# A change to a kernel

A Trainium2 kernel in raw Bass. Each change is traced through the code before it is run; then its result is given, and at the end why.

## The inputs

From the reference program:

~~~python
kernel_name = 'mk_vit_tower_d2_tok_img1024_r4_12b890'
~~~

The reference program's inputs, by name, type and shape:

~~~text
x: float32 [64, 3, 96, 96]
L0_tok_W: float32 [256, 768]
L0_tok_b: float32 [256]
L0_tok_cls_token: float32 [1, 1, 256]
L0_tok_pos_enc: float32 [1, 37, 256]
L0_attn_Wqkv: float32 [256, 768]
L0_attn_bqkv: float32 [768]
L0_attn_Wout: float32 [256, 256]
L0_attn_bout: float32 [256]
L0_attn_rel_emb: float32 [257, 16]
L0_ffn_sg: float32 [704, 256]
L0_ffn_su: float32 [704, 256]
L0_ffn_sd: float32 [256, 704]
L0_ffn_rg: float32 [7, 704, 256]
L0_ffn_ru: float32 [7, 704, 256]
L0_ffn_rd: float32 [7, 256, 704]
L0_ffn_wr: float32 [7, 256]
L0_ffn_rb: float32 [7]
L1_attn_Wq: float32 [256, 256]
L1_attn_Wk: float32 [256, 256]
L1_attn_Wv: float32 [256, 256]
L1_attn_Wo: float32 [256, 256]
L1_attn_bo: float32 [256]
L1_ffn_w_gate: int32 [768, 256]
L1_ffn_w_up: int32 [768, 256]
L1_ffn_w_down: int32 [256, 768]
~~~

## The kernel

This version passes the check below. Parts that the changes do not touch are left out, as marked.

~~~python
from collections import namedtuple
from contextlib import ExitStack
import concourse.bass as bass
import numpy as np
from concourse import mybir
ALU = mybir.AluOpType
ACT = mybir.ActivationFunctionType
# ... lines 8 to 13 stand in the diff
T = (SIDE // PATCH) ** 2 + 1
D = 256
DK = D // P
PK = CHANNELS * PATCH * PATCH // P
EK = PK + 1
ADDED = T + 2
TOKENS = IMAGES * T
GI = 8
GROUPS = IMAGES // GI
N = GI * T
PAIRS = GI // 2
W2 = 2 * T
PITCH = 64
NPAD = (GI - 1) * T + PITCH
HEADS = 16
HD = D // HEADS
HG = P // HD
HP = HEADS // 2
EXPERTS = 7
I0, I1 = 704, 768
SCALE1 = 1.0 / 127.0
EPS = 1e-5
BIG = 3.0e38
XW = D + 1
REGION = TOKENS + P
TILES = (2 * TOKENS + EXPERTS * (P - 1)) // P
SPARE = TILES - 2 * TOKENS // P
KT_MAX = -(-TOKENS // P)
# ... lines 42 to 47 stand in the diff
def vit_kernel(nc, xT, onehot, embW, embAdd, consts, qkv0, qkvb0, wo0, wob0, bias0, qkv1, wo1, wob1,
               gu0, dn0, ew, rT, rb, gu1, dn1, xs, ys, out):
    with ExitStack() as ctx:
        def sb(name, shape, dt=F32):
            return ctx.enter_context(nc.sbuf_tensor(name, shape, dt))
        def sem(name):
            return ctx.enter_context(nc.semaphore(name))
        ps = ctx.enter_context(nc.psum_tensor("ps", [P, 8, 512], F32))
        h = sb("h", [P, DK, TOKENS])
        cst = sb("cst", [P, CONST.width])
        ident, mean_w, ones = CONST.of(cst, "ident"), CONST.of(cst, "mean"), CONST.of(cst, "ones")
        before = CONST.of(cst, "before")[0:W2]
        headmask, prio = CONST.of(cst, "headmask"), CONST.of(cst, "prio")
# ... lines 61 to 101 stand in the diff
        cen = sb("cen", [P, DK, N])
        squ = sb("squ", [P, DK, N])
        lnv = sb("lnv", [P, N])
        rsd = sb("rsd", [P, N])
        xn = [sb(f"xn{b}", [P, DK, N]) for b in range(2)]
        vts = sb("vts", [P, PAIRS * 2 * XW])
        VT = vts[:, 0:DK * GI * 2 * PITCH].rearrange("p (c i a k) -> p c i a k", c=DK, i=GI, a=2)
# ... lines 109 to 111 left out
        Vb = [sb(f"Vb{b}", [P, 2, HP, 2 * HD]) for b in range(2)]
        mx = [sb(f"mx{b}", [P, HEADS]) for b in range(2)]
        sm = [sb(f"sm{b}", [P, HEADS]) for b in range(2)]
        rs = [sb(f"rs{b}", [P, HEADS]) for b in range(2)]
        shared = sb("shared", [P, EW])
        gu0_w = shared[:, 0:DK * 2 * I0].rearrange("p (c n) -> p c n", c=DK)
        dn0_w = shared[:, DK * 2 * I0:EW].rearrange("p (j n) -> p j n", j=6)
# ... lines 119 to 126 left out
        Hd = [sb(f"Hd{b}", [P, N]) for b in range(2)]
# ... lines 128 to 134 left out
        slots_f = sb("slots_f", [W2, 2, GROUPS, PAIRS])
        slots = sb("slots", [W2, 2, GROUPS, PAIRS], U32)
        slot_g = [sb(f"slot_g{b}", [W2, 2, PAIRS], U32) for b in range(2)]
        ends = sb("ends", [1, EXPERTS], I32)
        zero_x = sb("zero_x", [P, XW])
        table = sb("table", [1, 2, TILES], I32)
# ... lines 141 to 162 stand in the diff
        LOOPED = (GROUPS - 2) // 2
        def over_tiles(eng, step):
# ... lines 165 to 175 left out
        def over_body(eng, l, step):
            first, body, last = ORDERS[l]
# ... lines 178 to 183 left out
        def _(sp):
# ... lines 185 to 203 left out
            sp.wait_ge(s_scat, 128 * GROUPS)
            sp.wait_ge(s_pad, 16 * EXPERTS)
            sp.wait_ge(s_junk, 16 * SPARE)
            sp.wait_ge(s_table, 1)
            def load(t, b):
                row = sp.value_load(table[0:1, 1, bass.ds(t, 1)], min_val=0, max_val=ROWS - P)
                sp.dma_start(xt[b][:], xs[bass.ds(row, P), :]).then_inc(s_xt[b], 16)
            load(0, 0)
            load(1, 1)
            with sp.Fori(0, (TILES - 3) // 2) as i:
                for b in range(2):
                    sp.wait_ge(E.hd, FREE + 4 * i + 2 * b + 2)
                    load(2 * i + b + 2, b)
# ... lines 217 to 224 stand in the diff
                sp.wait_ge(F[1].y, FREE + 2 * g + 2)
                sp.dma_start(out[:, :, group(g)], h[:, :, group(g)]).then_inc(s_out, 16)
            sp.wait_ge(s_out, 16 * GROUPS)
        @block.gpsimd
        def _(pool):
            def km(a, l, n, p, b):
                pool.wait_ge(a.S_mm, n + 1)
                for c in range(DK):
                    src = KT[:, c, p * W2:(p + 1) * W2].unsqueeze(1).to_broadcast([P, HG, W2])
                    ins = pool.tensor_tensor(Km[p % 2][:, c], src, headmask.unsqueeze(2).to_broadcast([P, HG, W2]),
                                             ALU.mult)
                ins.then_inc(a.km, 1)
            def norm(s, g, b):
# ... lines 238 to 248 stand in the diff
                first, body, last = ORDERS[l]
                def step(g, b, X, more):
                    km(a, l, 4 * g + 2, 2, b)
                    km(a, l, 4 * g + 3, 3, b)
                    if more:
# ... lines 254 to 259 stand in the diff
                more = l == 1
                step(0, 0, first, more)
                with pool.Fori(0, (GROUPS - 4) // 2) as i:
                    for k in (1, 2):
                        step(2 * i + k, k % 2, body, more)
                step(GROUPS - 3, 1, body, more)
                step(GROUPS - 2, 0, body, False)
                step(GROUPS - 1, 1, last, False)
            def scatter(s, g, b):
                pool.wait_ge(s.r, RCHAIN * (g + 1))
                pool.wait_ge(s.rowA, FREE + g + 1)
                pool.wait_ge(s.rowB, FREE + g + 1)
                pool.sem_inc(s_turn, 1)
                for p in range(PAIRS):
                    for k in range(2):
                        pool.indirect_dma_start(xs, bass.IndirectOffsetOnAxis(slot[b][:, k, p:p + 1], 0),
                                                rows_x[b][:, p, k, :], None).then_inc(s_scat, 16)
# ... lines 277 to 289 stand in the diff
                over_groups(pool, step)
            def stores():
                pool.sem_inc(E.stored, FREE)
                def store(t, b):
# ... lines 294 to 296 left out
                    pool.sem_inc(E.stored, 1)
# ... lines 298 to 314 left out
            pool.memset(zero_t[:], 0.0).then_inc(s_zero, 1)
            pool.memset(QT[:, :, N:], 0.0).then_inc(s_zero, 1)
            pool.memset(vts[:], 0.0).then_inc(s_zero, 1)
            for b in range(2):
                pool.memset(Pr[b], 0.0).then_inc(s_zero, 1)
                pool.memset(Vb[b][:], 0.0).then_inc(s_zero, 1)
                pool.memset(On[b], 0.0).then_inc(s_zero, 1)
            pool.memset(bias[0][:], 0.0).then_inc(s_zero, 1)
            pool.memset(bias[1][:], 0.0).then_inc(s_zero, 1)
            pool.wait_ge(s_bias, 32)
            for l in range(2):
                for q in (0, PITCH):
                    tab = bias[l][q:q + T]
# ... lines 328 to 333 stand in the diff
            pool.memset(vts[:], 0.0)
            stores()
            pool.sem_inc(C.slot, FREE)
            pool.wait_ge(C.slots, 1)
            gather(0, 0)
            gather(1, 1)
            attention(1)
            ffn(1)
# ... lines 342 to 349 stand in the diff
            act.dma_start(r_w[:], rT).then_inc(s_rw, 16)
            act.dma_start(r_b[:], rb).then_inc(s_rw, 16)
            act.dma_start(gu0_w, gu0).then_inc(s_shw, 16)
            act.dma_start(dn0_w, dn0).then_inc(s_shw, 16)
            act.wait_ge(s_zero, 13)
            for q in (0, PITCH):
                act.dma_start(bias[0][q:q + T], bias0).then_inc(s_bias, 16)
            act.sem_inc(emb_cp, FREE)
            with act.Fori(0, GROUPS // 2) as i:
                for b in range(2):
                    g = 2 * i + b
                    act.wait_ge(emb_mm, FREE + g + 1)
                    act.activation(h[:, :, group(g)], ps[:, 2 * b:2 * b + 2, 0:N], ACT.Copy).then_inc(emb_cp, 1)
            def squares(s, g):
                act.wait_ge(s.cen, FREE + g + 1)
                act.activation(squ[:], cen[:], ACT.Square).then_inc(s.squ, 1)
            def deviation(s, g, bk):
                act.wait_ge(s.var_mm, g + 1)
# ... lines 368 to 377 stand in the diff
                    if k < 2 * DK:
                        dst, src = (QT, KT)[k // DK][:, k % DK, 0:N], ps[:, bk, 0:N]
                    else:
                        dst = VT[:, k % DK, :, :, 0:T]
                        src = ps[:, bk, 0:N].rearrange("p (i t) -> p i t", t=T).unsqueeze(2).to_broadcast([P, GI, 2, T])
                    act.activation(dst, src, ACT.Identity,
                                   bias=qkv_b[:, k:k + 1] if l == 0 else zero_t[:]).then_inc(a.proj, 1)
                def exps(n, p):
                    act.wait_ge(a.sc, FREE + n + 1)
                    act.wait_ge(a.PT_mm, n + 1)
                    act.wait_ge(a.sum, n + 1)
                    act.activation(Pr[p % 2][:, :, 0:T], Sc[p % 2], ACT.Exp).then_inc(a.ex, 1)
                def probs_t(n, p):
                    act.wait_ge(a.PT_mm, FREE + n + 1)
                    act.wait_ge(a.O_mm, n + 1)
                    src = ps[:, 4:6, :].rearrange("p b (h i q) -> p (b h) i q", h=HP // 2, i=2)[:, :, :, 0:T]
                    act.activation(PTs[p % 2], src, ACT.Copy).then_inc(a.PTs, 1)
# ... lines 395 to 402 stand in the diff
                    for half in range(2):
                        rows = slice(half * PITCH, half * PITCH + PITCH)
                        cols = slice(half * HD, half * HD + HD)
                        src = ps[rows, bk, :].rearrange("p (r w) -> p r w", w=2 * HD)[:, :, cols]
                        dst = Vb[p % 2][rows].rearrange("p i h w -> p (i h) w")[:, :, cols]
                        ins = act.activation(dst, src, ACT.Copy)
# ... lines 409 to 419 stand in the diff
                exps(0, 0)
                def step(g, b, X, turn):
                    n = 4 * g
                    values(n + 1, 1, X.bank("V1"))
# ... lines 424 to 429 left out
                    values(n + 2, 2, X.bank("V2"))
                    probs_t(n + 1, 1)
                    if not X.last:
# ... lines 433 to 443 stand in the diff
                            project(g + 1, 1 - b, k, X.bank(f"proj{k}"))
                    probs_t(n + 3, 3)
                    if not X.last:
                        for k in (4, 5):
                            project(g + 1, 1 - b, k, X.bank(f"proj{k}"))
                    out_t(n + 2, 2, X.bank("OT2"))
                    if not X.last:
                        values(n + 4, 0, X.bank("V0n"))
# ... lines 452 to 493 stand in the diff
                s = E
                for buf_free in (s.ht,):
                    act.sem_inc(buf_free, FREE)
                def gate(t, half):
                    act.wait_ge(s.gu_mm, 2 * t + half + 1)
                    act.activation(Sgt[:, half * IH:(half + 1) * IH], ps[:, half, 0:IH], ACT.Silu).then_inc(s.sg, 1)
                def hidden_t(t):
# ... lines 501 to 503 left out
                    act.activation(HTs[0:I0 - 5 * P, 5], ps[0:I0 - 5 * P, 5, P:2 * P], ACT.Copy).then_inc(s.ht, 1)
# ... lines 505 to 518 left out
        def _(dve):
            def centre(s, g, bk):
                dve.wait_ge(s.mean_mm, g + 1)
                dve.tensor_tensor(cen[:], h[:, :, group(g)], ps[:, bk, 0:N].unsqueeze(1).to_broadcast([P, DK, N]),
# ... lines 523 to 529 stand in the diff
                    dve.wait_ge(a.S_mm, FREE + n + 1)
                    dve.wait_ge(a.ex, n + 1)
                    src = ps[:, 2 * b:2 * b + 2, :].rearrange("p b (h k) -> p (b h) k", k=PITCH)[:, :, 0:T]
                    dve.scalar_tensor_tensor(out=Sb[b], in0=src, scalar=HD ** -0.5, in1=bias[l][:],
                                             op0=ALU.mult, op1=ALU.add).then_inc(a.sb, 1)
                    dve.wait_ge(a.sb, FREE + n + 1)
                    dve.tensor_reduce(mx[b][:], Sb[b], AX_X, ALU.max).then_inc(a.mx, 1)
                    dve.wait_ge(a.mx, FREE + n + 1)
                    dve.tensor_tensor(Sc[b], Sb[b], mx[b][:].unsqueeze(2).to_broadcast([P, HEADS, T]),
                                      ALU.subtract).then_inc(a.sc, 1)
                def sums(n, p):
                    b = p % 2
                    dve.wait_ge(a.ex, FREE + n + 1)
                    dve.tensor_reduce(sm[b][:], Pr[b][:, :, 0:T], AX_X, ALU.add).then_inc(a.sum, 1)
                    dve.wait_ge(a.sum, FREE + n + 1)
                    dve.reciprocal(rs[b][:], sm[b][:]).then_inc(a.rs, 1)
                def normalise(n, p, bk):
                    b = p % 2
                    dve.wait_ge(a.O_mm, FREE + n + 1)
                    dve.wait_ge(a.rs, FREE + n + 1)
                    dve.wait_ge(a.OT_mm, n + 1)
                    for i in range(2):
                        r = slice(i * PITCH, i * PITCH + T)
                        ins = dve.tensor_tensor(On[b][r].rearrange("p (h d) -> p h d", d=HD),
# ... lines 554 to 559 stand in the diff
                    dve.scalar_tensor_tensor(out=hm, in0=ps[:, bk, 0:N], scalar=out_b[l][:, m:m + 1], in1=hm,
                                             op0=ALU.add, op1=ALU.add).then_inc(a.res, 1)
                def add_routed(g, c, bk):
# ... lines 563 to 568 stand in the diff
                    add_routed(0, 1, 7)
                centre(a, 0, 6)
                softmax_in(0, 0)
                def step(g, b, X, turn):
                    n = 4 * g
                    if l == 1 and not X.last:
                        add_routed(g + 1, 0, X.bank("comb0"))
                        add_routed(g + 1, 1, X.bank("comb1"))
# ... lines 577 to 582 stand in the diff
                    normalise(n, 0, X.bank("O0"))
                    softmax_in(n + 2, 2)
                    if not X.first:
# ... lines 586 to 613 stand in the diff
                def t(i):
                    return rt[R, i].rearrange("p (a e) -> p a e", e=EXPERTS)
                def c(i):
                    return rt[R, i, 0:PAIRS]
                def wide(i):
                    return c(i).unsqueeze(2).to_broadcast([W2, PAIRS, EXPERTS])
                def linker(base):
                    done[0] = 0
                    def link(ins):
                        ins.then_inc(s.r, 1)
                        done[0] += 1
                        dve.wait_ge(s.r, base + done[0])
# ... lines 626 to 665 left out
                def table_of_tiles():
# ... lines 667 to 681 left out
                    used, tri = cut(at_a, 0, EXPERTS, KT_MAX), cut(at_a, 136, EXPERTS, EXPERTS)
# ... lines 683 to 705 left out
                    at = slots_f[:].rearrange("p k g a -> p (k g a)")
# ... lines 707 to 713 left out
                    dve.tensor_tensor(slots[:].rearrange("p k g a -> p (k g a)"), at_b[R, 0:n], at, ALU.add)\
                        .then_inc(C.slots, 1)
                    yield
                def add_y(g):
                    dve.wait_ge(s.dn_mm, FREE + 6 * g + 6)
                    for m in range(DK):
                        hm = h[:, m, group(g)]
                        dve.tensor_tensor(hm, hm, ps[:, 4 + m, 0:N], ALU.add).then_inc(s.y, 1)
                centre(s, 0, 6)
# ... lines 723 to 729 stand in the diff
                        if l == 0 and last and j < TABLE_PIECES:
                            next(pieces)
# ... lines 732 to 737 left out
            def routed():
                s = E
                for buf_free in (s.xt, s.hd, s.y):
                    dve.sem_inc(buf_free, FREE)
# ... lines 742 to 744 left out
                def gate(t, b, half):
                    dve.wait_ge(s.sg, 2 * t + half + 1)
                    cols = slice(half * IH, (half + 1) * IH)
# ... lines 748 to 774 left out
            dve.wait_ge(s_tab, 4)
# ... lines 776 to 778 left out
            dve.wait_ge(A[0].res, FREE + 2 * GROUPS)
            ffn(0)
            routed()
            dve.wait_ge(F[0].y, FREE + 2 * GROUPS)
            attention(1)
            dve.wait_ge(A[1].res, FREE + 2 * GROUPS)
            ffn(1)
        @block.tensor
# ... lines 787 to 792 stand in the diff
                for b in range(2):
                    g = 2 * i + b
                    pe.wait_ge(s_x[b], 16 * i + 16)
                    pe.wait_ge(emb_cp, g + 1)
                    for m in range(DK):
                        o = ps[:, 2 * b + m, 0:N]
                        cols = slice(m * P, m * P + P)
# ... lines 800 to 814 left out
            def attention(l):
# ... lines 816 to 818 left out
                def read_out(name, g):
# ... lines 820 to 823 left out
                    elif kind == "O":
                        pe.wait_ge(a.On, FREE + n + 1)
                    elif kind == "OT":
                        pe.wait_ge(a.OTs, FREE + n + 1)
                    elif kind == "comb":
                        pe.wait_ge(C.h, 2 * (g + 1) + k + 1)
                    elif kind == "mean":
                        pe.wait_ge(a.cen, FREE + g + 2)
                    elif kind == "var":
                        pe.wait_ge(a.lnv, FREE + g + 2)
                    elif kind == "proj":
                        pe.wait_ge(a.proj, FREE + 6 * (g + 1) + k + 1)
# ... lines 836 to 844 stand in the diff
                    pe.wait_ge(a.sb, n + 1)
                    for c in range(DK):
                        for i in range(2):
                            o = ps[i * PITCH:(i + 1) * PITCH, 2 * (p % 2) + c, :].rearrange("p (h k) -> p h k", k=PITCH)
                            q0 = (2 * p + i) * T
                            ins = mm(o[:, :, 0:T], QT[:, c, q0:q0 + PITCH], Km[p % 2][:, c, :, i * T:(i + 1) * T])
                    ins.then_inc(a.S_mm, 1)
                def values(n, p, b, bk):
                    for i in range(2):
                        for c in range(DK):
                            src = VT[:, c, 2 * p + i].rearrange("p a k -> p (a k)")
# ... lines 856 to 864 left out
                def outputs(n, p, bk):
                    pe.wait_ge(a.PTs, FREE + n + 1)
                    pe.wait_ge(a.Vb, FREE + n + 1)
# ... lines 868 to 872 left out
                def outputs_t(n, p, bk):
                    pe.wait_ge(a.On, FREE + n + 1)
                    for c in range(DK):
                        ins = pe.transpose(ps[:, bk, c * P:(c + 1) * P], On[p % 2][:, c * P:(c + 1) * P], ident)
                    ins.then_inc(a.OT_mm, 1)
# ... lines 878 to 884 stand in the diff
                    for p in range(PAIRS):
                        for k in range(2):
                            ins = mm(ps[:, bk, p * W2:(p + 1) * W2], yg[b][:, p, k, c * P:(c + 1) * P],
                                     ident[0:W2, 0:W2], k == 0, k == 1)
                    ins.then_inc((C.mm0, C.mm1)[c], 1)
                if l == 1:
                    pe.sem_inc(C.mm0, FREE)
                    pe.sem_inc(C.mm1, FREE)
                    for c in range(DK):
                        routed_out(0, 0, 0, c, 6 + c)
# ... lines 895 to 900 stand in the diff
                    elif k == 1:
                        pe.wait_ge(a.lnv, FREE + 1)
                    else:
                        pe.wait_ge(a.proj, FREE + k - 1)
                    project(0, 0, k, 6 + k % 2)
                scores(0, 0, 0)
                pe.wait_ge(a.proj, FREE + 6)
                values(0, 0, 0, 7)
                def step(g, b, X, turn):
                    n = 4 * g
                    def at(name, do, *args):
# ... lines 912 to 955 left out
                    if not X.last:
                        scores(n + 4, 0, 1 - b)
                        pe.wait_ge(a.proj, FREE + 6 * g + 12)
                        at("V0n", values, n + 4, 0, 1 - b)
                    else:
                        at("O3", outputs, n + 3, 3)
                        at("OT3", outputs_t, n + 3, 3)
# ... lines 963 to 988 stand in the diff
                        pe.wait_ge(s.xn, FREE + g + 1)
                        pe.wait_ge(s.cen, FREE + g + 1)
                        for p in range(PAIRS):
                            for c in range(DK):
                                ins = mm(ps[0:W2, 6, p * EXPERTS:(p + 1) * EXPERTS], xn[b][:, c, p * W2:(p + 1) * W2],
                                         r_w[:, c], c == 0, c == DK - 1)
                        ins.then_inc(s.lg_mm, 1)
# ... lines 996 to 1003 left out
                def counts(g):
                    if l == 0:
# ... lines 1006 to 1015 left out
                        ins.then_inc(s.cnt_mm, 1)
                mean(s, 0, 6)
                variance(s, 0, 7)
                logits(0, 0)
                if l == 0:
# ... lines 1021 to 1031 stand in the diff
                            pe.wait_ge(s.rowA, FREE + g + 1)
                            token_rows(g, b, 1)
                        if j == 2 and not last:
                            if l == 0:
                                pe.wait_ge(s.r, RCHAIN * (g + 1))
                            mean(s, g + 1, 6)
                        if j == 4 and not last:
                            if l == 0:
# ... lines 1040 to 1052 stand in the diff
                def tile_in(t, b, turn):
                    pe.wait_ge(s_xt[b], 16 * turn + 16)
                    pe.wait_ge(s.xt, FREE + t)
# ... lines 1056 to 1058 left out
                def gate_up_half(t, b, half, w):
                    pe.wait_ge(s.xt, FREE + t + 1)
                    pe.wait_ge(s.hd, FREE + 2 * t + half - 1)
                    for u in range(2):
                        for c in range(DK):
                            at = c * 2 * I0 + u * I0 + half * IH
# ... lines 1065 to 1105 left out
            pe.wait_ge(s_attw, 16 * 5)
            pe.wait_ge(s_zero, 13)
            pe.wait_ge(emb_cp, FREE + GROUPS)
            attention(0)
# ... lines 1110 to 1127 stand in the diff
class Packed:
    def __init__(self, **widths):
        self.at, self.width = {}, 0
        for name, w in widths.items():
            self.at[name] = (self.width, w)
# ... lines 1133 to 1138 left out
class Turn:
# ... lines 1140 to 1142 left out
        self.first, self.last = last_two[0] is None, "out0" in self.order
    @staticmethod
    def parts(name):
# ... lines 1146 to 1149 left out
    def bank(self, name):
        return 6 + self.order.index(name) % 2
# ... lines 1152 to 1157 left out
ORDERS = [(Turn(merge + _FIRST, (None, "V0n")), Turn(merge + _BODY, ("OT2", "V0n")), Turn(_LAST, ("OT2", "V0n")))
          for merge in ("", "comb0 comb1 ")]
_INS = "xT onehot embW embAdd consts qkv0 qkvb0 wo0 wob0 bias0 qkv1 wo1 wob1 gu0 dn0 ew rT rb gu1 dn1".split()
def kernel(**inputs):
# ... lines 1162 to 1165 left out
    def rows(w):
        return w.reshape(-1, P, w.shape[1]).transpose(1, 0, 2)
    def cols(b):
# ... lines 1169 to 1174 left out
    at = np.arange(N)
# ... lines 1176 to 1190 left out
    def gate_up(g, u):
        parts = [w[a:a + P] for a in range(0, g.shape[0], P) for w in (g, u)]
        return rows(np.concatenate(parts, axis=0).T)
    def down(d):
        w = d.T
        pad = -w.shape[0] % P
        return rows(np.concatenate([w, np.zeros((pad, D), w.dtype)], axis=0))
# ... lines 1198 to 1226 left out
    args = [nc.dram_tensor(k, a.shape, mybir.dt.from_np(a.dtype), kind="ExternalInput").ap() for k, a in arrays.items()]
# ... lines 1228 to 1234 left out
~~~

## The check

Each version is built for the chip and then run in the instruction-level simulator with its race detector on. The run must end, and the outputs must be finite and agree with the reference within bounds. A version can fail by a data race, a semaphore race, a deadlock, NaN or inf, wrong values, a read of memory that it has not written, or a refusal by the build. The simulator fills memory that was never written with NaN and refuses most reads of bytes that still belong to an earlier tile.

## Change 1, to the kernel above

~~~diff
--- before.py
+++ after.py
@@ -8,6 +8,7 @@
 F32 = mybir.dt.float32
 I32 = mybir.dt.int32
 U32 = mybir.dt.uint32
+F32R = mybir.dt.float32r
 AX_X = mybir.AxisListType.X
 P = 128
 IMAGES, CHANNELS, SIDE, PATCH = 64, 3, 96, 16
@@ -42,6 +43,7 @@
 ROWS = EXPERTS * REGION + SPARE * P
 EW = DK * 2 * I0 + 6 * D
 IH = I0 // 2
+ALL = slice(None)
 FREE = 2
 def hidden_chunks(width):
     return [min(P, width - a) for a in range(0, width, P)]
@@ -61,41 +63,42 @@
         region0 = CONST.of(cst, "region0")
         eps_t = sb("eps_t", [P, 1])
         zero_t = sb("zero_t", [P, 1])
+        arena_at = -(-nc.sbuf_base // 32) * 32
         arena = sb("arena", [P, EXPERTS * EW])
         used = [0]
-        def carve(*shape, rows=P, dt=F32):
-            n = int(np.prod(shape))
-            flat = arena[0:rows, used[0]:used[0] + n]
-            used[0] += n
+        def carve(name, *shape, rows=P, dt=F32):
+            t = nc.alloc_sbuf_tensor_at(name, [rows, *shape], dt, offset=arena_at + 4 * used[0])
+            used[0] += -(-int(np.prod(shape)) // 8) * 8
             assert used[0] <= EXPERTS * EW
-            flat = flat if dt == F32 else flat.bitcast(dt)
-            names = "abcd"[:len(shape)]
-            return flat.rearrange(f"p ({' '.join(names)}) -> p {' '.join(names)}",
-                                  **{k: w for k, w in zip(names[1:], shape[1:])})
-        KT = carve(DK, N)
-        Km = [carve(DK, HG, W2) for b in range(2)]
-        Sb = [carve(HEADS, T) for b in range(2)]
+            return t[:]
+        def halves(name, *shape):
+            return [carve(f"{name}_{part}", *shape, dt=F32R) for part in ("hi", "lo")]
+        KT = carve("KT", DK, N)
+        Km = [carve(f"Km{b}", DK, HG, W2) for b in range(2)]
+        Sb = [carve(f"Sb{b}", HEADS, T) for b in range(2)]
         Sc = Sb
-        PTs = [carve(HP, 2, T) for b in range(2)]
-        OTs = carve(DK, N)
-        QT = carve(DK, NPAD)
-        On = [carve(D) for b in range(2)]
+        PTs = [carve(f"PTs{b}", HP, 2, T) for b in range(2)]
+        OTs = halves("OTs", DK, N)
+        xa = halves("xa", DK, N)
+        QT = carve("QT", DK, NPAD)
+        On = [carve(f"On{b}", D) for b in range(2)]
+        qkv_w, out_w = carve("qkv_w", DK, 3 * D), carve("out_w", DK, D)
+        qkv_p, out_p = halves("qkv_p", DK, 3 * D), halves("out_p", DK, D)
         both = used[0]
-        emb_w = carve(PK, D)
-        emb_a = carve(D, rows=ADDED)
-        one_s = carve(N, rows=ADDED)
-        x_in = carve(2, PK, N)
-        qkv_w, out_w = [carve(DK, 3 * D)], [carve(DK, D)]
+        emb_w = carve("emb_w", PK, D)
+        emb_a = carve("emb_a", D, rows=ADDED)
+        one_s = carve("one_s", N, rows=ADDED)
+        x_in = carve("x_in", 2, PK, N)
         used[0] = both
-        qkv_w.append(carve(DK, 3 * D))
-        out_w.append(carve(DK, D))
-        gu1_at = used[0]
-        gu1_i = carve(DK, 2 * I1, dt=I32)
-        dn1_i = carve(6, D, dt=I32)
-        used[0] = gu1_at
-        gu1_w = carve(DK, 2 * I1)
-        dn1_w = carve(6, D)
-        yg = [carve(PAIRS, 2, D, rows=W2) for b in range(2)]
+        gu1_i = carve("gu1_i", DK, 2 * I1, dt=I32)
+        dn1_i = carve("dn1_i", 6, D, dt=I32)
+        merge = used[0]
+        yg = [carve(f"yg{b}", PAIRS, 2, D, rows=W2) for b in range(2)]
+        used[0] = merge
+        gu1_p, dn1_p = halves("gu1_p", DK, 2 * I1), halves("dn1_p", 6, D)
+        used[0] = 0
+        xf1 = [halves(f"xf1_{b}", DK, N) for b in range(2)]
+        Hf1 = [halves(f"Hf1_{b}", N) for b in range(2)]
         qkv_b = sb("qkv_b", [P, 3 * DK])
         out_b = [sb(f"out_b{l}", [P, DK]) for l in range(2)]
         bias = [sb(f"bias{l}", [P, HEADS, T]) for l in range(2)]
@@ -141,22 +144,24 @@
         s_cst, s_embw, s_out = sem("s_cst"), sem("s_embw"), sem("s_out")
         s_x = [sem("s_x0"), sem("s_x1")]
         s_attw, s_bias, s_rw, s_w1 = sem("s_attw"), sem("s_bias"), sem("s_rw"), sem("s_w1")
-        s_shw, s_exw, s_attw1 = sem("s_shw"), sem("s_exw"), sem("s_attw1")
+        s_shw, s_exw = sem("s_shw"), sem("s_exw")
         s_scat, s_junk, s_pad, s_table, s_t = sem("s_scat"), sem("s_junk"), sem("s_pad"), sem("s_table"), sem("s_t")
         s_ends = sem("s_ends")
+        s_upper, s_lower = sem("s_upper"), sem("s_lower")
         s_xt, s_yt = [sem("s_xt0"), sem("s_xt1")], sem("s_yt")
         s_turn = sem("s_turn")
         s_gat = [sem("s_gat0"), sem("s_gat1")]
-        s_zero, s_tab, s_deq = sem("s_zero"), sem("s_tab"), sem("s_deq")
+        s_zero, s_tab = sem("s_zero"), sem("s_tab")
         emb_mm, emb_cp = sem("emb_mm"), sem("emb_cp")
         def group(g, w=N):
             return bass.ds(g * N, w)
         def counted(names, prefix):
             return namedtuple("Semaphores", names)(*[sem(prefix + n) for n in names.split()])
         A = [counted("mean_mm var_mm proj_mm S_mm PT_mm V_mm O_mm OT_mm out_mm "
-                     "cen squ lnv rsd xn proj km sb mx sc ex sum rs PTs Vb On OTs res", f"a{l}_") for l in range(2)]
-        F = [counted("mean_mm var_mm lg_mm cnt_mm rowA_mm rowB_mm gu_mm dn_mm cen squ lnv rsd xn sent lg rowA rowB "
-                     "sg hd y r r_ex", f"f{l}_") for l in range(2)]
+                     "cen squ lnv rsd xn xh xl proj km sb mx sc ex sum rs PTs Vb On OTh OTs res", f"a{l}_") for l in range(2)]
+        ffn_sems = "mean_mm var_mm gu_mm dn_mm cen squ lnv rsd xn xh xl sg hd hh hl y"
+        routing_sems = " lg_mm cnt_mm rowA_mm rowB_mm sent lg rowA rowB r r_ex"
+        F = [counted(ffn_sems + routing_sems, "f0_"), counted(ffn_sems, "f1_")]
         E = counted("xt_mm gu_mm ht_mm y_mm xt sg hd ht y stored", "e_")
         C = counted("mm0 mm1 slots slot h", "c_")
         block = ctx.enter_context(nc.Block())
@@ -217,8 +222,8 @@
             sp.wait_ge(E.hd, FREE + 2 * TILES - 4)
             load(TILES - 1, 0)
             sp.wait_ge(E.y_mm, TILES)
-            sp.dma_start(qkv_w[1], qkv1).then_inc(s_attw1, 16)
-            sp.dma_start(out_w[1], wo1).then_inc(s_attw1, 16)
+            sp.dma_start(qkv_w, qkv1).then_inc(s_attw, 16)
+            sp.dma_start(out_w, wo1).then_inc(s_attw, 16)
             sp.dma_start(gu1_i, gu1).then_inc(s_w1, 16)
             sp.dma_start(dn1_i, dn1).then_inc(s_w1, 16)
             with sp.Fori(0, GROUPS) as g:
@@ -238,11 +243,18 @@
                 pool.wait_ge(s.rsd, FREE + g + 1)
                 pool.tensor_tensor(xn[b][:], cen[:], rsd[:].unsqueeze(1).to_broadcast([P, DK, N]),
                                    ALU.mult).then_inc(s.xn, 1)
+            def lower_x(s, g, b, x):
+                pool.wait_ge(s.xh, g + 1)
+                pool.tensor_tensor(x[1], xn[b][:], x[0].bitcast(F32), ALU.subtract).then_inc(s.xl, 1)
             def attention(l):
                 a = A[l]
+                pool.wait_ge(s_upper, 2 * l + 2)
+                pool.tensor_tensor(qkv_p[1], qkv_w, qkv_p[0].bitcast(F32), ALU.subtract).then_inc(s_lower, 1)
+                pool.tensor_tensor(out_p[1], out_w, out_p[0].bitcast(F32), ALU.subtract).then_inc(s_lower, 1)
                 pool.sem_inc(a.xn, FREE)
                 pool.sem_inc(a.km, FREE)
                 norm(a, 0, 0)
+                lower_x(a, 0, 0, xa)
                 pool.wait_ge(a.proj, FREE + 4)
                 km(a, l, 0, 0, 0)
                 km(a, l, 1, 1, 0)
@@ -254,6 +266,7 @@
                         gather(g + 2, b)
                     if not X.last:
                         norm(a, g + 1, 1 - b)
+                        lower_x(a, g + 1, 1 - b, xa)
                         pool.wait_ge(a.proj, FREE + 6 * g + 10)
                         km(a, l, 4 * g + 4, 0, 1 - b)
                         km(a, l, 4 * g + 5, 1, 1 - b)
@@ -277,13 +290,18 @@
             def ffn(l):
                 s = F[l]
                 pool.sem_inc(s.xn, FREE)
-                pool.sem_inc(s.sent, FREE)
+                if l == 0:
+                    pool.sem_inc(s.sent, FREE)
                 norm(s, 0, 0)
+                if l == 1:
+                    lower_x(s, 0, 0, xf1[0])
                 def step(g, b, last):
                     if l == 0:
                         scatter(s, g, b)
                     if not last:
                         norm(s, g + 1, 1 - b)
+                        if l == 1:
+                            lower_x(s, g + 1, 1 - b, xf1[1 - b])
                     if l == 0:
                         pool.wait_ge(s_scat, 128 * (g + 1))
                         pool.sem_inc(s.sent, 1)
@@ -328,6 +346,7 @@
                     pool.affine_select(out=tab, in_=tab, compare_op=ALU.is_ge, fill=-BIG, base=0,
                                        pattern=[[0, HEADS], [-1, T]], channel_multiplier=1).then_inc(s_tab, 1)
             pool.wait_ge(s_cst, 16)
+            pool.wait_ge(s_tab, 4)
             attention(0)
             ffn(0)
             pool.memset(prs[:], 0.0)
@@ -342,8 +361,8 @@
         @block.scalar
         def _(act):
             act.dma_start(cst[:], consts).then_inc(s_cst, 16)
-            act.dma_start(qkv_w[0], qkv0).then_inc(s_attw, 16)
-            act.dma_start(out_w[0], wo0).then_inc(s_attw, 16)
+            act.dma_start(qkv_w, qkv0).then_inc(s_attw, 16)
+            act.dma_start(out_w, wo0).then_inc(s_attw, 16)
             for l, ob in enumerate((wob0, wob1)):
                 act.dma_start(out_b[l][:], ob).then_inc(s_attw, 16)
             act.dma_start(qkv_b[:], qkvb0).then_inc(s_attw, 16)
@@ -368,10 +387,16 @@
                 act.activation(lnv[:], ps[:, bk, 0:N], ACT.Ln, bias=eps_t[:]).then_inc(s.lnv, 1)
                 act.wait_ge(s.lnv, FREE + g + 1)
                 act.activation(rsd[:], lnv[:], ACT.Exp, bias=zero_t[:], scale=-0.5).then_inc(s.rsd, 1)
+            def upper_x(s, g, b, x):
+                act.wait_ge(s.xn, FREE + g + 1)
+                act.activation(x[0], xn[b][:], ACT.Copy).then_inc(s.xh, 1)
             def attention(l):
                 a = A[l]
                 act.preload_act_table_set("natural_log_exp_and_others")
-                for buf_free in (a.squ, a.lnv, a.rsd, a.proj, a.ex, a.PTs, a.Vb, a.OTs):
+                act.wait_ge(s_attw, 16 * (5, 7)[l])
+                act.activation(qkv_p[0], qkv_w, ACT.Copy).then_inc(s_upper, 1)
+                act.activation(out_p[0], out_w, ACT.Copy).then_inc(s_upper, 1)
+                for buf_free in (a.squ, a.lnv, a.rsd, a.proj, a.ex, a.PTs, a.Vb):
                     act.sem_inc(buf_free, FREE)
                 def project(g, b, k, bk):
                     act.wait_ge(a.proj_mm, 6 * g + k + 1)
@@ -395,8 +420,8 @@
                 def out_t(n, p, bk):
                     act.wait_ge(a.OT_mm, FREE + n + 1)
                     src = ps[:, bk, 0:DK * P].rearrange("p (c i q) -> p c i q", c=DK, i=2)[:, :, :, 0:T]
-                    dst = OTs[:, :, p * W2:(p + 1) * W2].rearrange("p c (i q) -> p c i q", i=2)
-                    act.activation(dst, src, ACT.Copy).then_inc(a.OTs, 1)
+                    dst = OTs[0][:, :, p * W2:(p + 1) * W2].rearrange("p c (i q) -> p c i q", i=2)
+                    act.activation(dst, src, ACT.Copy).then_inc(a.OTh, 1)
                 def values(n, p, bk):
                     act.wait_ge(a.V_mm, n + 1)
                     act.wait_ge(a.O_mm, n + 1)
@@ -409,11 +434,13 @@
                     ins.then_inc(a.Vb, 1)
                 def dequantise():
                     act.wait_ge(s_w1, 32)
-                    act.activation(gu1_w, gu1_i, ACT.Copy, scale=SCALE1).then_inc(s_deq, 1)
-                    act.activation(dn1_w, dn1_i, ACT.Copy, scale=SCALE1).then_inc(s_deq, 1)
+                    act.wait_ge(C.h, 2 * GROUPS)
+                    act.activation(gu1_p[0], gu1_i, ACT.Copy, scale=SCALE1).then_inc(s_upper, 1)
+                    act.activation(dn1_p[0], dn1_i, ACT.Copy, scale=SCALE1).then_inc(s_upper, 1)
                 first, body, last = ORDERS[l]
                 squares(a, 0)
                 deviation(a, 0, 7)
+                upper_x(a, 0, 0, xa)
                 for k in range(6):
                     project(0, 0, k, 6 + k % 2)
                 values(0, 0, 7)
@@ -433,11 +460,13 @@
                         deviation(a, g + 1, X.bank("var"))
                     exps(n + 2, 2)
                     out_t(n, 0, X.bank("OT0"))
+                    if not X.last:
+                        upper_x(a, g + 1, 1 - b, xa)
                     values(n + 3, 3, X.bank("V3"))
                     probs_t(n + 2, 2)
                     exps(n + 3, 3)
                     out_t(n + 1, 1, X.bank("OT1"))
-                    if l == 1 and X.first:
+                    if l == 1 and X.last:
                         dequantise()
                     if not X.last:
                         for k in range(4):
@@ -452,42 +481,53 @@
                         exps(n + 4, 0)
                 over_body(act, l, step)
                 out_t(4 * GROUPS - 1, 3, last.bank("OT3"))
-            def silus(s, g, rows):
+            def upper_hidden(s, n, j, r):
+                act.wait_ge(s.hd, FREE + n + 1)
+                act.wait_ge(s.dn_mm, n + 1)
+                act.activation(Hf1[j % 2][0][0:r], Hd[j % 2][0:r], ACT.Copy).then_inc(s.hh, 1)
+            def silus(s, g, rows, halved):
                 for j, r in enumerate(rows):
                     act.wait_ge(s.gu_mm, len(rows) * g + j + 1)
                     act.wait_ge(s.hd, len(rows) * g + j + 1)
                     act.activation(Sg[j % 2][0:r], ps[0:r, 2 * (j % 2), 0:N], ACT.Silu).then_inc(s.sg, 1)
+                    if halved:
+                        upper_hidden(s, len(rows) * g + j, j, r)
                     yield j
             def ffn(l):
                 s = F[l]
-                for buf_free in (s.squ, s.lnv, s.rsd, s.rowA, s.rowB):
+                for buf_free in (s.squ, s.lnv, s.rsd) + ((s.rowA, s.rowB) if l == 0 else ()):
                     act.sem_inc(buf_free, FREE)
                 def r_exp(g):
                     if l == 0:
                         act.wait_ge(s.r, RCHAIN * g + 10)
                         act.activation(rt[0:W2, 9, 0:PAIRS], rt[0:W2, 8, 0:PAIRS], ACT.Exp).then_inc(s.r_ex, 1)
-                def rows(g, b, half, mm_done, done):
+                def rows(g, b, half):
                     if l == 0:
+                        mm_done, done = (s.rowA_mm, s.rowB_mm)[half], (s.rowA, s.rowB)[half]
                         act.wait_ge(mm_done, g + 1)
                         src = ps[0:W2, 7, :].rearrange("p (a d) -> p a d", a=2).unsqueeze(2).to_broadcast([W2, 2, 2, D])
                         act.activation(rows_x[b][:, 2 * half:2 * half + 2, :, 0:D], src, ACT.Copy).then_inc(done, 1)
                 squares(s, 0)
                 deviation(s, 0, 7)
-                rows(0, 0, 0, s.rowA_mm, s.rowA)
+                if l == 1:
+                    upper_x(s, 0, 0, xf1[0])
+                rows(0, 0, 0)
                 r_exp(0)
                 def step(g, b, last):
-                    for j in silus(s, g, hidden_chunks((I0, I1)[l])):
+                    for j in silus(s, g, hidden_chunks((I0, I1)[l]), l == 1):
                         if j == 0:
-                            rows(g, b, 1, s.rowB_mm, s.rowB)
+                            rows(g, b, 1)
                         if j == 2 and not last:
                             squares(s, g + 1)
                         if j == 4 and not last:
                             act.preload_act_table_set("natural_log_exp_and_others")
                             deviation(s, g + 1, 7)
                     if not last:
+                        if l == 1:
+                            upper_x(s, g + 1, 1 - b, xf1[1 - b])
                         if l == 0:
                             act.wait_ge(s.sent, g + 2)
-                        rows(g + 1, 1 - b, 0, s.rowA_mm, s.rowA)
+                        rows(g + 1, 1 - b, 0)
                         r_exp(g + 1)
                 over_groups(act, step)
             def routed():
@@ -523,7 +563,7 @@
                                   ALU.subtract).then_inc(s.cen, 1)
             def attention(l):
                 a = A[l]
-                for buf_free in (a.cen, a.sb, a.mx, a.sc, a.sum, a.rs, a.On, a.res):
+                for buf_free in (a.cen, a.sb, a.mx, a.sc, a.sum, a.rs, a.On, a.OTs, a.res):
                     dve.sem_inc(buf_free, FREE)
                 def softmax_in(n, p):
                     b = p % 2
@@ -554,6 +594,12 @@
                                                 ps[r, bk, 0:D].rearrange("p (h d) -> p h d", d=HD),
                                                 rs[b][r].unsqueeze(2).to_broadcast([T, HEADS, HD]), ALU.mult)
                     ins.then_inc(a.On, 1)
+                def lower_out(n, p, bk):
+                    dve.wait_ge(a.OTh, n + 1)
+                    cols = slice(p * W2, (p + 1) * W2)
+                    src = ps[:, bk, 0:DK * P].rearrange("p (c i q) -> p c i q", c=DK, i=2)[:, :, :, 0:T]
+                    upper, lower = [t[:, :, cols].rearrange("p c (i q) -> p c i q", i=2) for t in OTs]
+                    dve.tensor_tensor(lower, src, upper.bitcast(F32), ALU.subtract).then_inc(a.OTs, 1)
                 def residual(g, m, bk):
                     dve.wait_ge(a.out_mm, 2 * g + m + 1)
                     hm = h[:, m, group(g)]
@@ -563,6 +609,11 @@
                     dve.wait_ge((C.mm0, C.mm1)[c], FREE + g + 1)
                     hc = h[:, c, group(g)]
                     dve.tensor_tensor(hc, hc, ps[:, bk, 0:N], ALU.add).then_inc(C.h, 1)
+                def lower_weights():
+                    for k, (w, parts) in enumerate(((gu1_i, gu1_p), (dn1_i, dn1_p))):
+                        dve.wait_ge(s_upper, 5 + k)
+                        dve.scalar_tensor_tensor(out=parts[1], in0=w, scalar=SCALE1, in1=parts[0].bitcast(F32),
+                                                 op0=ALU.mult, op1=ALU.subtract).then_inc(s_lower, 1)
                 first, body, last = ORDERS[l]
                 if l == 1:
                     add_routed(0, 0, 6)
@@ -577,6 +628,8 @@
                     if not X.first:
                         normalise(n - 1, 3, X.bank("O3p"))
                     softmax_in(n + 1, 1)
+                    if not X.first:
+                        lower_out(n - 1, 3, X.bank("OT3p"))
                     if not X.last:
                         centre(a, g + 1, X.bank("mean"))
                     sums(n, 0)
@@ -586,28 +639,40 @@
                         residual(g - 1, 0, X.bank("out0p"))
                         residual(g - 1, 1, X.bank("out1p"))
                     sums(n + 1, 1)
+                    lower_out(n, 0, X.bank("OT0"))
                     normalise(n + 1, 1, X.bank("O1"))
                     softmax_in(n + 3, 3)
+                    if l == 1 and X.last:
+                        lower_weights()
+                    lower_out(n + 1, 1, X.bank("OT1"))
                     sums(n + 2, 2)
                     normalise(n + 2, 2, X.bank("O2"))
                     sums(n + 3, 3)
+                    lower_out(n + 2, 2, X.bank("OT2"))
                     if not X.last:
                         softmax_in(n + 4, 0)
                 over_body(dve, l, step)
                 normalise(4 * GROUPS - 1, 3, last.bank("O3"))
+                lower_out(4 * GROUPS - 1, 3, last.bank("OT3"))
                 residual(GROUPS - 1, 0, last.bank("out0"))
                 residual(GROUPS - 1, 1, last.bank("out1"))
-            def gates(s, g, rows):
+            def gates(s, g, rows, halved):
                 for j, r in enumerate(rows):
                     n = len(rows) * g + j
                     dve.wait_ge(s.sg, n + 1)
                     dve.wait_ge(s.dn_mm, n + 1)
                     up = ps[0:P, 2 * (j % 2) + 1, 0:N] if r == P else ps[r:2 * r, 2 * (j % 2), 0:N]
+                    if halved:
+                        dve.wait_ge(s.hl, n + 1)
                     dve.tensor_tensor(Hd[j % 2][0:r], Sg[j % 2][0:r], up, ALU.mult).then_inc(s.hd, 1)
+                    if halved:
+                        dve.wait_ge(s.hh, n + 1)
+                        upper, lower = [t[0:r] for t in Hf1[j % 2]]
+                        dve.tensor_tensor(lower, Hd[j % 2][0:r], upper.bitcast(F32), ALU.subtract).then_inc(s.hl, 1)
                     yield j
             def ffn(l):
                 s = F[l]
-                for buf_free in (s.cen, s.hd, s.y, s.lg):
+                for buf_free in (s.cen, s.hd, s.hl, s.y) + ((s.lg,) if l == 0 else ()):
                     dve.sem_inc(buf_free, FREE)
                 R = slice(0, W2)
                 done = [0]
@@ -723,7 +788,7 @@
                 if l == 0:
                     route(0, 0)
                 def step(g, b, last):
-                    for j in gates(s, g, hidden_chunks((I0, I1)[l])):
+                    for j in gates(s, g, hidden_chunks((I0, I1)[l]), l == 1):
                         if l == 0 and j == 0:
                             slots_of(g, b)
                             pieces = table_of_tiles()
@@ -787,6 +852,12 @@
         def _(pe):
             def mm(out_, lhsT, rhs, start=True, stop=True):
                 return pe.matmul(out_, lhsT, rhs, start=start, stop=stop)
+            def mm3(out_, w, x, start=True, stop=True):
+                pe.matmul(out_, w[1], x[0], start=start, stop=False)
+                pe.matmul(out_, w[0], x[1], start=False, stop=False)
+                return pe.matmul(out_, w[0], x[0], start=False, stop=stop)
+            def part(pair, *at):
+                return [t[at] for t in pair]
             pe.sem_inc(emb_mm, FREE)
             pe.wait_ge(s_embw, 48)
             with pe.Fori(0, GROUPS // 2) as i:
@@ -836,9 +907,10 @@
                     elif kind == "out":
                         pe.wait_ge(a.res, FREE + 2 * (g + later) + k + 1)
                 def project(g, b, k, bk):
-                    pe.wait_ge(a.xn, FREE + g + 1)
+                    pe.wait_ge(a.xl, g + 1)
                     for c in range(DK):
-                        ins = mm(ps[:, bk, 0:N], qkv_w[l][:, c, k * P:(k + 1) * P], xn[b][:, c], c == 0, c == DK - 1)
+                        ins = mm3(ps[:, bk, 0:N], part(qkv_p, ALL, c, slice(k * P, (k + 1) * P)), part(xa, ALL, c),
+                                  c == 0, c == DK - 1)
                     ins.then_inc(a.proj_mm, 1)
                 def scores(n, p, b):
                     pe.wait_ge(a.km, FREE + n + 1)
@@ -878,7 +950,8 @@
                 def out_proj(g, m, bk):
                     pe.wait_ge(a.OTs, FREE + 4 * g + 4)
                     for c in range(DK):
-                        ins = mm(ps[:, bk, 0:N], out_w[l][:, c, m * P:(m + 1) * P], OTs[:, c], c == 0, c == DK - 1)
+                        ins = mm3(ps[:, bk, 0:N], part(out_p, ALL, c, slice(m * P, (m + 1) * P)), part(OTs, ALL, c),
+                                  c == 0, c == DK - 1)
                     ins.then_inc(a.out_mm, 1)
                 def routed_out(g, b, turn, c, bk):
                     pe.wait_ge(s_gat[b], 128 * turn + 128)
@@ -895,6 +968,7 @@
                     pe.wait_ge(C.h, 2)
                 mean(a, 0, 6)
                 variance(a, 0, 7)
+                pe.wait_ge(s_lower, 2 * l + 2)
                 for k in range(6):
                     if k == 0:
                         pe.wait_ge(a.cen, FREE + 1)
@@ -963,26 +1037,34 @@
                         at("out0", out_proj, g, 0)
                         at("out1", out_proj, g, 1)
                 over_body(pe, l, step)
-            def gate_up(s, g, j, rows, w, x):
+            def gate_up(s, g, j, rows, product, w, x):
                 nj = len(rows)
                 pe.wait_ge(s.hd, nj * g + j + 1)
                 for half in range(2 if rows[j] == P else 1):
                     c0 = (2 * j + half) * P
                     for c in range(DK):
-                        ins = mm(ps[:, 2 * (j % 2) + half, 0:N], w[:, c, c0:c0 + P], x(c), c == 0, c == DK - 1)
+                        ins = product(ps[:, 2 * (j % 2) + half, 0:N], w(c, slice(c0, c0 + P)), x(c), c == 0, c == DK - 1)
                 ins.then_inc(s.gu_mm, 1)
-            def down(s, g, j, rows, w):
+            def down(s, g, j, rows, product, w, hidden):
                 nj, r = len(rows), rows[j]
-                pe.wait_ge(s.hd, FREE + nj * g + j + 1)
+                pe.wait_ge(s.hl if product is mm3 else s.hd, FREE + nj * g + j + 1)
                 if j == 0:
                     pe.wait_ge(s.y, FREE + 2 * g)
                 for m in range(DK):
-                    ins = pe.matmul(ps[:, 4 + m, 0:N], w[0:r, j, m * P:(m + 1) * P], Hd[j % 2][0:r],
-                                    start=(j == 0), stop=(j == nj - 1))
+                    ins = product(ps[:, 4 + m, 0:N], w(slice(0, r), j, slice(m * P, (m + 1) * P)), hidden(j % 2, slice(0, r)),
+                                  start=(j == 0), stop=(j == nj - 1))
                 ins.then_inc(s.dn_mm, 1)
-            def ffn(l, w_gu, w_dn):
+            def ffn(l):
                 s = F[l]
                 rows = hidden_chunks((I0, I1)[l])
+                if l == 0:
+                    product = mm
+                    w_gu, w_dn = (lambda c, cols: gu0_w[:, c, cols]), (lambda r, j, cols: dn0_w[r, j, cols])
+                    x_of, hidden = (lambda b, c: xn[b][:, c]), (lambda b, r: Hd[b][r])
+                else:
+                    product = mm3
+                    w_gu, w_dn = (lambda c, cols: part(gu1_p, ALL, c, cols)), (lambda r, j, cols: part(dn1_p, r, j, cols))
+                    x_of, hidden = (lambda b, c: part(xf1[b], ALL, c)), (lambda b, r: part(Hf1[b], r))
                 pe.sem_inc(s.dn_mm, FREE)
                 def logits(g, b):
                     if l == 0:
@@ -1021,11 +1103,14 @@
                     pe.wait_ge(s.lnv, FREE + 1)
                 token_rows(0, 0, 0)
                 def step(g, b, last):
-                    x = lambda c: xn[b][:, c]
-                    pe.wait_ge(s.xn, FREE + g + 1)
+                    x = lambda c: x_of(b, c)
+                    if l == 0:
+                        pe.wait_ge(s.xn, FREE + g + 1)
+                    else:
+                        pe.wait_ge(s.xl, g + 1)
                     nj = len(rows)
                     for j in range(nj):
-                        gate_up(s, g, j, rows, w_gu, x)
+                        gate_up(s, g, j, rows, product, w_gu, x)
                         if j == 1 and l == 0:
                             pe.wait_ge(s.lg, FREE + g + 1)
                             counts(g)
@@ -1040,13 +1125,13 @@
                                 pe.wait_ge(s.rowB, FREE + g + 1)
                             variance(s, g + 1, 7)
                         if j:
-                            down(s, g, j - 1, rows, w_dn)
+                            down(s, g, j - 1, rows, product, w_dn, hidden)
                         if j == nj - 1 and not last:
                             logits(g + 1, 1 - b)
                             if l == 0:
                                 pe.wait_ge(s.lnv, FREE + g + 2)
                             token_rows(g + 1, 1 - b, 0)
-                    down(s, g, nj - 1, rows, w_dn)
+                    down(s, g, nj - 1, rows, product, w_dn, hidden)
                 over_groups(pe, step)
             def routed():
                 s = E
@@ -1110,18 +1195,17 @@
             pe.wait_ge(A[0].res, FREE + 2 * GROUPS)
             pe.wait_ge(s_shw, 32)
             pe.wait_ge(s_rw, 32)
-            ffn(0, gu0_w, dn0_w)
+            ffn(0)
             pe.wait_ge(F[0].y, FREE + 2 * GROUPS)
             pe.wait_ge(F[0].rowB, FREE + GROUPS)
             pe.wait_ge(s_table, 1)
             pe.wait_ge(s_exw, 16 * EXPERTS)
             routed()
             pe.wait_ge(E.y, FREE + TILES)
-            pe.wait_ge(s_attw1, 32)
             attention(1)
             pe.wait_ge(A[1].res, FREE + 2 * GROUPS)
-            pe.wait_ge(s_deq, 2)
-            ffn(1, gu1_w, dn1_w)
+            pe.wait_ge(s_lower, 6)
+            ffn(1)
 ROUTE = 18
 RCHAIN = ROUTE + 8
 TABLE_PIECES = 4
~~~

### Trace

1. Hunks, in order.
- F32R and `ALL` are added. `carve` now makes named tensors at `arena_at + 4*used`, rounded to 8 words, over the arena.
- New pairs: OTs, xa, qkv_p, out_p, gu1_p, dn1_p, xf1, Hf1. qkv_w and out_w become single buffers.
- Semaphores: s_attw1 and s_deq go. s_upper, s_lower, xh, xl, OTh, hh, hl arrive. F[1] loses the routing names.
- SP: the layer 1 weights count on s_attw.
- Pool: `lower_x`, weight lower halves, a wait on s_tab.
- ACT: `upper_x`, weight upper halves, OTh. `dequantise` moves to the last turn. `upper_hidden` is new.
- DVE: `lower_out`, `lower_weights`, lower halves in `gates`. OTs counts on DVE.
- PE: `mm3`, waits on xl, hl, s_lower.

2. Space. T = 37, N = 296, W2 = 74, NPAD = 323; EW = 2816 + 1536 = 4352 words, and the arena has 30464.
- KT 592, Km 2368, Sb 1184, PTs 1184, OTs 1184, xa 1184, QT 648 (646 rounded), On 512, qkv_w 1536, out_w 512, qkv_p 3072, out_p 1024: `both` = 15000.
- Embedding: 1536 + 256 + 296 + 3552 ends at 20640.
- gu1_i and dn1_i take 4608, so `merge` = 19608. yg ends at 23704; gu1_p and dn1_p end at 28824.
- xf1 takes 0 to 2368, Hf1 2368 to 3552.
All fit. The overlays to test are gu1_p on yg, and xf1/Hf1 on KT, Km and Sb0. The arena itself does not grow.

3. Weight halves, layer 0. ACT waits s_attw 80, which is the five printed loads, and writes qkv_p[0] and out_p[0]: s_upper 1, 2. Pool waits s_upper 2 and raises s_lower to 2; PE waits s_lower 2 before `project`. qkv_p lies below `both`, so embedding buffers do not touch it.

4. Layer 1. SP loads qkv_w after `sp.wait_ge(E.y_mm, TILES)`, when PE has finished the expert weights. s_attw reaches 112; ACT waits 16*7. s_upper becomes 4, pool waits 4, s_lower becomes 4, PE waits 4. Can the two extra increments satisfy a wait for 80? No: they follow E.y_mm, and PE passed its `s_attw, 16 * 5` and all of layer 0 before that.

5. xa is one buffer where xn had two. Does `upper_x(a, g+1)` overwrite xa while PE projects group g? ACT evacuates all six projections of group g in the previous turn, each behind `act.wait_ge(a.proj_mm, 6 * g + k + 1)`. For g = 0 this is the prologue, for g = 4 turn 3. Pool's lower write waits xh, which ACT raises after that. The upper half read by pool is complete before xl, hence before those projections. Ordered.

6. `lower_x` reads xn written by `norm` just before on the same engine. The Trainium skill's GPSIMD page says successive Pool instructions are no barrier between cores. Here pool waits xh g+1, and ACT raised it after waiting `s.xn, FREE + g + 1`, so the write has completed.

7. PE no longer waits xn for projections and layer 1 gate-up. That wait also protected cen and rsd against the next centring. xl g+1 comes after xh g+1, which comes after xn FREE+g+1; nothing is lost. xn[1-b] is rewritten after rsd(g+1), which ACT issues after its `upper_x(g-1)`; the other reader is pool itself, whose `lower_x(g-1)` raises the xl that PE waits for before the variance matmuls that rsd(g+1) waits behind.

8. OTs. ACT copies the OT bank and raises OTh; `lower_out` waits `a.OTh, n + 1`, then reads the same bank. ACT and DVE therefore do not meet in it. PE reuses the bank behind OTs, now raised by DVE only, with FREE from DVE too. `out_proj` waits FREE+4g+4: both halves of four pairs. Overwriting the lower half for n = 4g follows both residuals of g-1, which wait out_mm. For the upper half ACT waits OT_mm only; the PE order of out1p before OT0 is in lines 912 to 955, unseen, and the change does not edit it.

9. Can `lower_out` close a cycle? OT3p: DVE has issued `normalise(n-1, 3)` and `softmax_in(n+1, 1)` first. ACT's matching `out_t` is among the lines left out, ahead of `values(n + 2...)`, and before squares, which needs the later centre. OT0: `exps(n + 2)` precedes `out_t(n, 0)` on ACT, so the PE order already had to supply scores n+2 before the bank was released. OT1: likewise `exps(n + 3)` before `out_t(n + 1)`. OT2 comes after `sums(n + 3)`, whose exps ACT issued earlier. OT3 in the epilogue is straight. No cycle in the printed lines.

10. Does `upper_x` in the middle of a turn stall ACT for ever? It needs pool's `norm(g+1)`, behind km 4g+2 and 4g+3, which wait `S_mm, n + 1`; assuming the usual FREE offset, that is scores two earlier, so 4g+1 at most. rsd(g+1) is issued by ACT before. Pool then waits xh, which follows. `gather` before `norm` was already ahead of the projections.

11. `dequantise` in the last turn waits s_w1 32 and C.h 16. C.h gets two from the prologue and two in each of seven turns: 16. So DVE has added all merged rows, PE has read yg, and gu1_p can overwrite it. The int32 sources end at 19608, below it. s_upper 5 and 6 let DVE write s_lower 5 and 6; PE waits 6 before `ffn(1)`. Pool's 3 and 4 precede PE's passage, so no mixed counts.

12. Layer 1 hidden. n = 0: silu, sg 1; DVE waits hl 1 (FREE 2), writes Hd, hd 3; ACT waits hd 3 and dn_mm 1, writes Hf1[0][0], hh 1; DVE waits hh 1, writes the lower half, hl 3; PE waits `s.hl` 3. n = 2: ACT and DVE wait dn_mm 3, FREE plus down 0, before reusing slot 0. DVE's overwrite of Hd[0] follows hh 1, the ACT read. At the last, n = 47, waits read 50 and 48, which match. ACT waits gates(j) before squares at j = 2; gates(j) needs gate_up(j), Silu(j) and the down of two chunks earlier, which PE issues before gate_up(j). No cycle.

13. xf1 and Hf1 over KT, Km and Sb0: DVE enters ffn(1) after `A[1].res` is full, and cen, squ, rsd, xn all follow, so no attention access is open. xf1[1-b] is rewritten at the end of step g, after ACT has seen all gu_mm of g-1.

14. Operands. Both sides of each `mm3` product are F32R, written as F32R by ACT, Pool or DVE. start is set only on the first product of c = 0 or j = 0. `lower_out` has one PSUM input, and the Pool subtractions use SBUF only. Its output has three free dims (2, 2, 37), which the three-dimensional layout holds. The Trainium skill does not say what shapes float32r demands; 296 columns and 128 rows are regular. Three of four cross products leave only lower times lower, a small error.

15. F[1] lacks the routing semaphores: the printed uses of `s.sent`, `s.lg`, `s.rowA`, `s.rowB` are guarded by l == 0. Others sit in functions whose printed calls or whose bodies are guarded; some bodies are left out.

16. Forecast: no fault found. The riskiest new access is `lower_out` reading the OT bank, closed by `dve.wait_ge(a.OTh, n + 1)`, and by the OTs count on DVE for bank reuse. The remaining risk is a cycle through the unseen PE order, or a builder refusal of F32R operands or overlaid tensors. A pass is expected.

Verdict before the run: it passes the check (chance of passing: 77 in 100).

### Result

The version read memory that it had not written, or went out of bounds.

~~~text
RuntimeError: Attempt to read data for sbuf tensor QT_60 (id: 22) accessed memory that's potentially conflicting with
  - arena (line 54, 
~~~

## Trying a fix

The cut message says a read of `QT` met bytes belonging to `arena`, whose record says line 54. `scores` for p = 3, i = 1 starts at 259 and reads to 323; projections write only 0 to 295. Columns 296 to 322 are zeroed once, at the start, and the expert weights likely fill `arena` after that. The new `carve` turned `QT` from a view of `arena` into a tensor of its own, so layer 1 reads another tensor's bytes. `On` has gaps too: `normalise` writes rows 0 to 36 and 64 to 100, `outputs_t` reads all 128. `QT` needs zeroing in layer 1 after the expert reads and before PE; the try zeroes `On` there as well. Pool's `s_upper` wait for 4 follows `E.y_mm`; `s_lower` 4 then releases PE.

~~~diff
--- before.py
+++ after.py
@@ -250,4 +250,8 @@
                 a = A[l]
                 pool.wait_ge(s_upper, 2 * l + 2)
+                if l == 1:
+                    pool.memset(QT[:, :, N:], 0.0)
+                    for b in range(2):
+                        pool.memset(On[b], 0.0)
                 pool.tensor_tensor(qkv_p[1], qkv_w, qkv_p[0].bitcast(F32), ALU.subtract).then_inc(s_lower, 1)
                 pool.tensor_tensor(out_p[1], out_w, out_p[0].bitcast(F32), ALU.subtract).then_inc(s_lower, 1)
~~~

With ACT's projections, the memsets give every byte of `QT` and `On` that layer 1 reads an owner of that name. They follow PE's last expert read through `E.y_mm`, `s_attw` and `s_upper`, and precede scores and `normalise` through `s_lower` 4, whose increments sit on later Pool instructions over the same 128 partitions. No count or space changes. The other carved tensors appear fully written before use. The remaining risk is a fault later in layer 1, which the first stop hid. Chance of passing: 80 in 100.

The patched version passed the check.

The run bears out the cause, and the refusal is gone: layer 1 now writes QT's tail before reading it. The patch probably only quiets the check, because the padding that it zeroes does not reach the outputs. No run tested the `On` memsets alone, and the patched version was not run on a chip. That expert weights fill `arena` rests on left-out lines, as the try says. After `stores()` is likely another place, though its waits are left out.

## Why change 1 failed

The rule, from the check and the message, is that for most reads the bytes must have been last written under the tensor that reads them.

Likely only the checker objects. Before the change the same padding was also zeroed only at the start, in the printed lines, but its reads were views of the buffer that the weights fill. The stale values are finite if they are the expert weights, whose loads are left out, and `probs_t` and `out_t` drop the padding by `[:, :, :, 0:T]`. No chip run was made.

The trace in hindsight. Step 2 went wrong: "The overlays to test are gu1_p on yg, and xf1/Hf1 on KT, Km and Sb0." It assumed carved tensors overlay only one another, though each also lies on `arena`. Step 4 came close, with PE having "finished the expert weights", but followed only qkv_w across that boundary. No step asked who writes QT's tail or On's gaps before layer 1 reads them.

A hint stood in the printed code: `pool.memset(vts[:], 0.0)` is repeated before layer 1, while the printed memsets of QT and On all precede `attention(0)`. Step 16's "no fault found" was therefore false; it placed the remaining risk in the PE order or in a build refusal, not in a read of stale padding. The arena sums of step 2 recount correctly.

To carry over. When views of one buffer become separate tensors at the same addresses, check every padding element that is read but zeroed only once. If the underlying buffer is rewritten in between, this check needs, for most reads (here the matmul's read of QT), the padding written again under the new tensor before that read, even where the padding does not reach the outputs.
